# A change to a kernel

A Trainium2 kernel in raw Bass. Each change is traced through the code before it is run; then its result is given, and at the end why.

## The inputs

The reference program's inputs, by name, type and shape:

~~~text
L0_attn_a_hidden_states: float32 [2, 1024, 128]
L0_attn_a_norm_w: float32 [128]
L0_attn_a_W_in: float32 [128, 512]
L0_attn_a_conv_w: float32 [256, 1, 4]
L0_attn_a_W_x: float32 [256, 96]
L0_attn_a_W_dt: float32 [64, 256]
L0_attn_a_b_dt: float32 [256]
L0_attn_a_A_log: float32 [256, 16]
L0_attn_a_D_param: float32 [256]
L0_attn_a_W_out: float32 [256, 128]
L0_attn_b_W_query: float32 [128, 128]
L0_attn_b_W_key: float32 [128, 128]
L0_attn_b_W_value: float32 [128, 128]
L0_ffn_W1: float32 [128, 512]
L0_ffn_b1: float32 [512]
L0_ffn_quantum_phases: float32 [512]
L0_ffn_quantum_weights_real: float32 [512]
L0_ffn_quantum_weights_imag: float32 [512]
L0_ffn_W2: float32 [512, 128]
L0_ffn_b2: float32 [128]
~~~

## The kernel

This version passes the check below. Parts that the changes do not touch are left out, as marked.

~~~python
from contextlib import ExitStack
import numpy as np
import concourse.bass as bass
from concourse import mybir
ALU = mybir.AluOpType
ACT = mybir.ActivationFunctionType
AX_X = mybir.AxisListType.X
F32 = mybir.dt.float32
BF16 = mybir.dt.bfloat16
P = 128
BATCH, SEQ, D = 2, 1024, 128
TILES = SEQ // P
E, NST, RANK, KCONV = 256, 16, 64, 4
EH = E // P
F = 512
FC = F // P
CH = 512
NCH = SEQ // CH
TPC = CH // P
B3 = 96
SLOTS = 4
STEPS = NST * EH
NPT = 4
QK = float(1.0 / np.sqrt(D))
LN_EPS, RMS_EPS = 1e-5, 1e-6
ROUND = 1.5 * 2.0 ** 23
TWO_PI = 2.0 * np.pi
# ... lines 28 to 31 left out
PI_LO = float(np.nextafter(np.float32(np.pi), np.float32(0)))
ATANH = (2.0000000076817575, 0.6666632164139702, 0.4002459522991947, 0.27965157756134756, 0.28157778314218707)
DA, BB, YY, SIDE = 0, 2, 3, 5
TAIL = 13
def outs(name, k):
    return [(name + "_out", k, h) for h in range(EH)]
def convolved(k, h):
    return [("x", k, h, 0), ("x", k, h, 1)]
ALONE = (
    [("norm", 0, p) for p in range(4)] + [("silu_tables", 0), ("norm", 0, 4), ("turn", 0), ("turn", 1), ("turned", 0), ("turned", 1)]
    + convolved(0, 0) + [("norm", 1, 0), ("x_out", 0, 0)] + convolved(0, 1) + [("x_out", 0, 1), ("z", 0, 0), ("z", 0, 1)] + outs("z", 0)
    + [("exp_tables", 0), ("norm", 1, 1), ("xdb", 0), ("xdb_out", 0), ("dt", 0, 0), ("dt", 0, 1), ("norm", 1, 2)] + outs("dt", 0)
    + [("norm", 1, 3), ("b3", 0), ("tail", 0, 0), ("tail", 0, 1), ("b3_out", 0), ("b3_high", 0), ("norm", 1, 4), ("b3_rest", 0)]
    + [("tail", 0, 2), ("tail", 0, 3), ("turn", 2), ("turn", 3), ("tail", 0, 4), ("b3_mid", 0), ("turned", 2), ("turned", 3)]
    + [("tail", 0, 5), ("b3_low", 0), ("tail", 0, 6), ("silu_tables", 1)] + convolved(1, 0) + [("x_out", 1, 0)] + convolved(1, 1)
    + [("x_out", 1, 1), ("z", 1, 0), ("z", 1, 1)] + outs("z", 1) + [("exp_tables", 1)] + [("tail", 0, p) for p in range(7, TAIL)]
)
BESIDE = [
    [("xdb", 1)],
    [("xdb_out", 1), ("dt", 1, 0), ("dt", 1, 1)],
    outs("dt", 1) + [("b3", 1), ("tail", 1, 0)],
    [("b3_out", 1), ("x", 2, 0, 0), ("tail", 1, 1)],
    [("b3_high", 1), ("x", 2, 0, 1), ("tail", 1, 2)],
    [("x_out", 2, 0), ("x", 2, 1, 0), ("b3_rest", 1), ("tail", 1, 3)],
    [("x", 2, 1, 1), ("b3_mid", 1), ("tail", 1, 4)],
# ... lines 57 to 81 left out
]
def side_use(step):
    name, k = step[:2]
    if name in ("turn", "xdb", "b3"):
        return [(name, k, 1)]
    if name in ("z", "dt") or name == "x" and step[3] == 0:
        return [(f"{name}{step[2]}", k, 1)]
    return []
SIDE_USES = (
    sum((side_use(s) for s in ALONE), [])
    + sum((side_use(s) for n in range(NST + 6) for s in BESIDE[n]), []) + [("out", 0, 1)]
    + sum((side_use(s) for n in range(NST + 6, 2 * NST) for s in BESIDE[n]), []) + [("out", 1, 1)]
    + [("norm2", 0, 2), ("norm3", 0, 2), ("qkv", 0, 6), ("out", 2, 1), ("out", 3, 1),
       ("norm4", 0, 2), ("norm2", 1, 2), ("norm3", 1, 2), ("qkv", 1, 6), ("norm4", 1, 2)]
)
FIRST, DONE = {}, {}
BANK, BEFORE = [], []
# ... lines 99 to 105 left out
NORMS = [("norm1", 0), ("norm1", 1), ("norm2", 0), ("norm3", 0), ("norm4", 0), ("norm2", 1), ("norm3", 1), ("norm4", 1)]
ROOTS = {n: i + min(i, 2) for i, n in enumerate(NORMS)}
FFNS = [("norm2", 0), ("norm4", 0), ("norm2", 1), ("norm4", 1)]
ADDS = [("norm1", 0), ("norm1", 1)] + FFNS
def build(nc, hidden, norm_w, w_in, conv_w, w_x, w_dt, b_dt, a_log, d_param, w_out,
          w_q, w_k, w_v, w1, b1, phases, q_real, q_imag, w2, b2, out):
    with ExitStack() as ctx:
        def sb(name, shape, dt=F32):
            return ctx.enter_context(nc.sbuf_tensor(name, shape, dt))
        def sem(name):
            return ctx.enter_context(nc.semaphore(name))
        x_tok = sb("x_tok", [P, BATCH * TILES, D])
        xn = sb("xn", [P, TILES, D])
# ... lines 119 to 129 left out
        convw_sb = sb("convw_sb", [P, E * KCONV])
# ... lines 131 to 133 left out
        a_sb = sb("a_sb", [P, EH, NST])
# ... lines 135 to 147 left out
        b3 = sb("b3", [B3, BATCH, SEQ], BF16)
        b3_mid = sb("b3_mid", [B3, CH], BF16)
        b3_rest = sb("b3_rest", [B3, CH])
# ... lines 151 to 157 left out
        rstd = sb("rstd", [P, TILES])
        rstd2 = sb("rstd2", [P, TILES])
# ... lines 160 to 178 left out
        def as_slots(t):
            return t.rearrange("p h (s t) -> p (h s) t", t=CH)
        x1 = convw_sb[:, :].rearrange("p (i d) -> p i d", d=D)
        hid, tbuf, turn = as_slots(ebuf[:, :, :]), as_slots(sbuf_[:, :, :]), as_slots(s2buf[:, :, :])
# ... lines 183 to 186 left out
        def qT(b):
            return du[:, b, 0, :]
        def kT(b):
            return du[:, b, 1, :]
        c_dram = nc.dram_tensor("c_scratch", [BATCH, NST, SEQ], F32, kind="Internal").ap()
        ps = ctx.enter_context(nc.psum_tensor("ps", [P, 8, CH], F32))
        x_loaded = [sem(f"x_loaded{b}") for b in range(BATCH)]
        mamba_w_loaded = sem("mamba_w_loaded")
        small_w_loaded = sem("small_w_loaded")
        late_w_loaded = sem("late_w_loaded")
        consts_made = sem("consts_made")
# ... lines 198 to 204 left out
        trig_done = sem("trig_done")
        a_exp = sem("a_exp")
        a_ready = sem("a_ready")
        side_filled = sem("side_filled")
        side_copied = sem("side_copied")
        var_ready = sem("var_ready")
        rstd_guess = sem("rstd_guess")
        xn_ready = sem("xn_ready")
        x_added = sem("x_added")
        wconv_ready = sem("wconv_ready")
        u_ready = sem("u_ready")
        z_ready = sem("z_ready")
        b3_high = sem("b3_high")
        b3_rest_ready = sem("b3_rest_ready")
        b3_mid_ready = sem("b3_mid_ready")
# ... lines 220 to 261 left out
            def __init__(self, eng, s):
                self.eng, self.s, self.n = eng, s, 0
            def add(self, ins):
                ins.then_inc(self.s, 1)
                self.n += 1
            def wait(self):
                self.eng.wait_ge(self.s, self.n)
            def link(self, ins):
                self.add(ins)
                self.wait()
        def is0(v):
            return isinstance(v, int) and v == 0
        x_dram = hidden.rearrange("b (t p) d -> b p t d", p=P)
        out_dram = out.rearrange("b (t p) d -> b p t d", p=P)
        def x_of(b):
            return x_tok[:, b * TILES:(b + 1) * TILES, :]
        def flat(ap):
            return ap.rearrange("p a t -> p (a t)")
        def cols(k):
            return slice(k % NCH * CH, (k % NCH + 1) * CH)
        def b3_full(k):
            return du[0:B3, k // NCH, 0, cols(k)]
        def xT_of(b):
            return xnT[:, b, KCONV - 1:]
# ... lines 286 to 289 left out
        N_SMALL, N_MAMBA, N_LATE = 5, 5, 9
        block = ctx.enter_context(nc.Block())
        @block.sync
        def _(sp):
# ... lines 294 to 298 left out
            sp.dma_start(wout_sb[:, :, :], w_out.rearrange("(p c) d -> p c d", c=EH)).then_inc(mamba_w_loaded, 16)
            sp.dma_start(convw_sb[:, :], conv_w.rearrange("e o k -> (e o k)").partition_broadcast(P)).then_inc(small_w_loaded, 16)
            sp.dma_start(a_sb[:, :, :], a_log.rearrange("(p c) n -> p c n", c=EH)).then_inc(small_w_loaded, 16)
            sp.dma_start(bdt_sb[:, :], b_dt.rearrange("(p c) -> p c", c=EH)).then_inc(small_w_loaded, 16)
            sp.dma_start(dpar_sb[:, :], d_param.rearrange("(p c) -> p c", c=EH)).then_inc(small_w_loaded, 16)
            sp.dma_start(theta[:, :], phases.rearrange("(p c) -> p c", c=FC)).then_inc(small_w_loaded, 16)
            sp.dma_start(x_of(1), x_dram[1]).then_inc(x_loaded[1], 16)
            for dst, src in ((b1_sb, b1), (wr_sb, q_real), (wi_sb, q_imag)):
                sp.dma_start(dst[:, :], src.rearrange("(p c) -> p c", c=FC)).then_inc(late_w_loaded, 16)
            sp.dma_start(b2_sb[:, :], b2.partition_broadcast(P)).then_inc(late_w_loaded, 16)
            sp.dma_start(w1_sb[:, :], w1).then_inc(late_w_loaded, 16)
            sp.dma_start(w2_sb[:, :, :], w2.rearrange("(p c) d -> p c d", c=FC)).then_inc(late_w_loaded, 16)
            for dst, src in ((wq_sb, w_q), (wk_sb, w_k), (wv_sb, w_v)):
                sp.dma_start(dst[:, :], src).then_inc(late_w_loaded, 16)
            for q in range(BATCH * NCH):
                b, c = q // NCH, q % NCH
# ... lines 315 to 328 left out
        def _(pool):
            chain = Chain(pool, pool_chain)
            g = nc.gpsimd
            g.memset(two[:, :], 2.0).then_inc(consts_made, 1)
            chain.link(g.memset(ident[:, :], 0.0))
            g.affine_select(out=ident[:, :], in_=ident[:, :], compare_op=ALU.not_equal, fill=1.0, base=0,
                            pattern=[[-1, P]], channel_multiplier=1).then_inc(consts_made, 1)
            chain.link(g.memset(wb3_sb[:, :, :], 0.0))
            pool.wait_ge(mamba_w_loaded, 16 * N_MAMBA)
            for part in range(3):
                ins = g.tensor_copy(wb3_sb[:, :, 32 * part:32 * part + NST], wx_sb[:, :, RANK:RANK + NST])
            ins.then_inc(wb3_ready, 1)
            chain.link(g.memset(bsel[:, :, :], 0.0))
            for part in range(3):
                ins = g.affine_select(out=bsel[:, :, :], in_=bsel[:, :, :], compare_op=ALU.not_equal, fill=1.0,
                                      base=-32 * part, pattern=[[-1, NST], [0, P]], channel_multiplier=1)
                if part < 2:
                    chain.link(ins)
            ins.then_inc(consts_made, 1)
            def products(q, i, r):
                k = i * (2 * NPT) + (q * STEPS + 2 * r)
                c_row = flat(c_all[:, bass.ds(i * NPT + r, 1), :])
                for h in range(EH):
                    if h == 0 and r % 2 == 0:
                        pool.wait_ge(c_loaded, i * 32 + (16 * (q * NST // 2 + r // 2 + 1)))
                    pool.wait_ge(h_ready, k + (h + 1))
                    if not (q == 0 and is0(i) and r < 2):
                        pool.wait_ge(y_added, k + (h + 1 - SLOTS))
                    if not isinstance(i, int):
                        pool.nop(nofuse=True)
                    sl = (2 * r + h) % SLOTS
                    g.tensor_tensor(prod[:, sl, :], hs[:, sl, :], c_row, ALU.mult).then_inc(prod_ready, 1)
            def key_tile(J, col, first):
                if not first:
                    pool.wait_ge(scores_ready, J)
                if not isinstance(J, int):
                    pool.nop(nofuse=True)
                g.tensor_copy(kstat[:, :], kT(0)[:, bass.ds(col, P)]).then_inc(kstat_ready, 1)
            def add_bias(norm):
                pool.wait_ge(xn_ready, 2 * NORMS.index(norm) + 2)
                b = norm[1]
                g.tensor_tensor(x_of(b), x_of(b), b2_sb[:, :].unsqueeze(1).to_broadcast([P, TILES, D]), ALU.add)\
                    .then_inc(x_added, 1)
            def ffn(ffns):
                for norm in ffns:
                    for v in range(8):
                        U = 8 * FFNS.index(norm) + v
                        sl = U % SLOTS
                        pool.wait_ge(whole_ready, U + 1)
                        g.tensor_tensor(jbuf[:, sl, :], turn[:, sl, :], jbuf[:, sl, :], ALU.subtract).then_inc(part_ready, 1)
            def step(name, k, *args):
                if name == "tail" and k >= NCH and args[0] == 12:
                    b = k // NCH
                    pool.wait_ge(delta_ready, k - NCH + 1)
                    g.tensor_tensor(du[:, b, :, cols(k)], delta[:, b, :, cols(k)], u[:, b, :, cols(k)], ALU.mult).then_inc(du_ready, 1)
            def beside(n):
                for st in BESIDE[n]:
                    step(*st)
            def add_ln(b):
                pool.wait_ge(xn_ready, 2 * b + 2)
                g.tensor_tensor(x_of(b), x_of(b), x1, ALU.add).then_inc(x_added, 1)
            add_ln(0)
            add_ln(1)
            for q in range(NCH):
                for n in range(NST):
                    products(q, n // NPT, n % NPT)
                    beside(NST * q + n)
            add_bias(FFNS[0])
            ffn(FFNS[0:1])
            pool.wait_ge(side_copied, DONE["qkv", 0])
            key_tile(0, 0, True)
            for q in range(NCH, 2 * NCH):
                def tile(i, first):
                    J = i + (q - NCH) * NPT
                    for r in range(NPT):
                        products(q, i, r)
                        if r == 1 and not (q == 2 * NCH - 1 and first == "last"):
                            key_tile(J + 1, i * P + ((q - NCH) * NPT * P + P), False)
# ... lines 407 to 416 left out
        def _(act):
            chain = Chain(act, act_chain)
            s = nc.scalar
            def exp_tables():
                s.preload_act_table_set("natural_log_exp_and_others")
            def silu_sin_tables():
                s.preload_act_table_set("silu_and_others")
            def root(m):
                act.wait_ge(var_ready, m + 1)
                chain.link(s.activation(lnv[:, :], var_eps[:, :], ACT.Ln))
                s.activation(rstd0[:, :], lnv[:, :], ACT.Exp, scale=-0.5).then_inc(rstd_guess, 1)
            def copy_out(use, dsts, rows=P, bias=None, func=None):
                for t, dst in enumerate(dsts):
                    w = FIRST[use] + t
                    act.wait_ge(side_filled, w + 1)
                    src = ps[0:rows, BANK[w], :]
                    if func is not None:
                        s.activation(dst, src, func).then_inc(side_copied, 1)
                    elif bias is None:
                        s.copy(dst, src).then_inc(side_copied, 1)
                    else:
                        s.activation(dst, src, ACT.Identity, bias=bias).then_inc(side_copied, 1)
            def halves(ap):
                return [ap[:, t * CH:(t + 1) * CH] for t in range(2)]
            def norm_copies(norm):
                copy_out(norm, halves(xT_of(norm[1])))
            def step(name, k, *args):
                b = k // NCH
                if name == "norm":
                    if args[0] in (1, 3):
                        root(ROOTS["norm1", k] + args[0] // 2)
                elif name == "turned":
                    copy_out(("turn", k), [xT_of(b)[:, cols(k)]])
                elif name in ("x_out", "z_out"):
                    h = args[0]
                    copy_out((f"{name[0]}{h}", k), [(u if name == "x_out" else zs)[:, b, h, cols(k)]], func=ACT.Silu if k < NCH else None)
                elif name == "silu_tables":
                    silu_sin_tables()
                elif name == "exp_tables":
                    exp_tables()
                elif name == "silu":
                    act.wait_ge(side_copied, DONE["x1", k + 1])
                    silu_sin_tables()
                    s.activation(u[:, b, :, :], u[:, b, :, :], ACT.Silu).then_inc(u_ready, 1)
                    exp_tables()
                elif name == "xdb_out":
                    if k >= NCH:
                        act.wait_ge(c_stored, 16 * (k - NCH + 1))
                    copy_out(("xdb", k), [xdb[:, cols(k)]], rows=RANK + 2 * NST)
                elif name == "dt_out":
                    h = args[0]
                    if k >= NCH:
                        act.wait_ge(du_ready, k - NCH + 1)
                    copy_out((f"dt{h}", k), [ebuf[:, h, cols(k)]], bias=bdt_sb[:, h:h + 1])
                elif name == "b3_out":
                    copy_out(("b3", k), [b3_full(k)], rows=B3)
                elif name == "b3_high":
                    act.wait_ge(side_copied, DONE["b3", k])
                    s.copy(b3[:, b, cols(k)], b3_full(k)).then_inc(b3_high, 1)
                elif name == "b3_mid":
                    act.wait_ge(b3_rest_ready, k + 1)
                    s.copy(b3[32:64, b, cols(k)], b3_rest[32:64, :]).then_inc(b3_mid_ready, 1)
                    s.copy(b3_mid[64:96, :], b3_rest[64:96, :]).then_inc(b3_mid_ready, 1)
                elif name == "tail":
                    softplus(k, *args)
            def softplus(k, p):
# ... lines 483 to 493 left out
                elif p == 3:
                    chain.wait()
                    s.activation(sbuf_[:, :, lo:hi], sbuf_[:, :, lo:hi], ACT.Exp, scale=-1.0).then_inc(e_ready, 1)
                elif p == 5:
                    act.wait_ge(s_ready, k + 1)
                    s.activation(s2buf[:, :, lo:hi], sbuf_[:, :, lo:hi], ACT.Square).then_inc(s2_ready, 1)
            def beside(n):
                for st in BESIDE[n]:
                    step(*st)
            def decays(q, i, r):
                b, c = q // NCH, q % NCH
                k = i * (2 * NPT) + (q * STEPS + 2 * r)
                for h in range(EH):
                    if not (q == 0 and is0(i) and r == 0):
                        act.wait_ge(h_ready, k + (h - 1))
                    s.activation(ps[:, DA + h, :], delta[:, b, h, c * CH:(c + 1) * CH], ACT.Exp,
                                 scale=a_sb[:, h, bass.ds(i * NPT + r, 1)]).then_inc(dA_ready, 1)
                    if c == 0 and not (is0(i) and r == 0):
                        sl = (2 * r + h - 2) % SLOTS
                        s.copy(state[:, bass.ds(i * (2 * NPT) + (2 * r + h - 2), 1)], hs[:, sl, CH - 1:CH])
            def last_states(q):
                for j in range(STEPS - 2, STEPS):
                    act.wait_ge(h_ready, q * STEPS + j + 1)
                    chain.add(s.copy(state[:, j:j + 1], hs[:, j % SLOTS, CH - 1:CH]))
            def mamba_out(q):
                copy_out(("out", q), [y2[:, 0, :]])
            def ffn(ffns):
# ... lines 521 to 524 left out
                def evict(norm, v):
                    U = 8 * FFNS.index(norm) + v
                    act.wait_ge(hid_in_psum, U + 1)
                    if U >= SLOTS:
                        act.wait_ge(q_ready, U - SLOTS + 1)
                    s.activation(hid[:, U % SLOTS, :], ps[:, 5 + v % 2, :], ACT.Identity,
                                 bias=b1_sb[:, v % FC:v % FC + 1]).then_inc(hid_ready, 1)
                def turns(norm, v):
                    U = 8 * FFNS.index(norm) + v
                    act.wait_ge(arg_ready, U + 1)
                    s.activation(turn[:, U % SLOTS, :], tbuf[:, U % SLOTS, :], ACT.Identity, bias=rho_turns[:, v % FC:v % FC + 1],
                                 scale=INV_2PI).then_inc(turns_ready, 1)
                def sine(norm, v):
                    U = 8 * FFNS.index(norm) + v
                    act.wait_ge(part_ready, U + 1)
                    s.activation(sn[:, U % SLOTS, :], jbuf[:, U % SLOTS, :], ACT.Sin, scale=2 * PI_LO).then_inc(sin_ready, 1)
                def relu(norm, v):
                    U = 8 * FFNS.index(norm) + v
                    act.wait_ge(q_ready, U + 1)
                    s.activation(act_sb[:, U % SLOTS, :], act_sb[:, U % SLOTS, :], ACT.Relu).then_inc(act_ready, 1)
# ... lines 545 to 554 left out
            def qkv_copies(b):
                copy_out(("qkv", b), halves(qT(b)) + halves(kT(b)) + [flat(vt[:, 4 * t:4 * t + 4, :]) for t in range(2)])
            def probabilities(J, par, bank, reuse):
                act.wait_ge(negm_ready, J + 1)
                if reuse:
                    act.wait_ge(pT_in_psum, (J - reuse) * 2 + 2)
                    act.wait_ge(rinv_ready, J - reuse + 1)
                s.activation(pm[:, par, :], flat(ps[:, bank:bank + 2, :]), ACT.Exp, bias=negm[:, par:par + 1],
                             scale=QK, accum_out=rsum[:, par:par + 1]).then_inc(probs_ready, 1)
            def pT_copy(J, par, low, high, reuse):
                act.wait_ge(pT_in_psum, J * 2 + 1)
                if reuse:
                    act.wait_ge(attn_out, J - reuse + 1)
                s.copy(flat(pT[:, par, 0:4, :]), ps[:, low, :]).then_inc(pT_low, 1)
                if high is not None:
                    act.wait_ge(pT_in_psum, J * 2 + 2)
                    s.copy(flat(pT[:, par, 4:8, :]), ps[:, high, :]).then_inc(pT_high, 1)
            silu_sin_tables()
            act.wait_ge(trig_args, 1)
            s.activation(trig[:, 4:6, :], trig[:, 0:2, :], ACT.Sin).then_inc(trig_done, 1)
            exp_tables()
            act.wait_ge(small_w_loaded, 16 * N_SMALL)
            s.activation(a_sb[:, :, :], a_sb[:, :, :], ACT.Exp).then_inc(a_exp, 1)
            act.wait_ge(consts_made, 3)
            for st in ALONE:
                step(*st)
            act.wait_ge(a_ready, 1)
            for q in range(NCH):
                act.wait_ge(du_ready, q + 1)
                for n in range(NST):
# ... lines 585 to 597 left out
            for q in range(NCH, 2 * NCH):
                act.wait_ge(du_ready, q + 1)
                def tile(i, first, first_tile):
                    J = i + (q - NCH) * NPT
                    for r in range(NPT):
                        if r == 2:
                            probabilities(J, 0, SIDE, 0 if first else 1)
                        decays(q, i, r)
                        if q > NCH and first_tile and r == 0:
                            last_states(q - 1)
                        if r == 3:
                            pT_copy(J, 0, SIDE, SIDE + 1, 0 if first else 1)
# ... lines 610 to 625 left out
            with act.Fori(0, TILES // 2 - 1) as i:
                for par in range(2):
                    J = i * 2 + (TILES + par)
# ... lines 629 to 636 left out
        def _(dve):
            chain = Chain(dve, dve_chain)
            v_ = nc.vector
            def newton_step(m, dst):
                dve.wait_ge(rstd_guess, m + 1)
                chain.link(v_.tensor_tensor(newton[:, :], rstd0[:, :], rstd0[:, :], ALU.mult))
                chain.link(v_.tensor_tensor(newton[:, :], newton[:, :], var_eps[:, :], ALU.mult))
                chain.link(v_.tensor_scalar(newton[:, :], newton[:, :], -0.5, 1.5, ALU.mult, ALU.add))
                chain.link(v_.tensor_tensor(dst[:, :], rstd0[:, :], newton[:, :], ALU.mult))
            def moments(b):
                xb = x_of(b)
                for t in range(TILES):
                    chain.add(v_.bn_stats(stats[:, t, :], xb[:, t, :]))
                chain.wait()
                for t in range(TILES):
                    chain.add(v_.bn_aggr(mv[:, t, :], stats[:, t, :]))
                chain.wait()
                v_.tensor_scalar(var_eps[:, :], mv[:, :, 1], LN_EPS, None, ALU.add).then_inc(var_ready, 1)
            def normalise(b, dst, scale, signal):
                for t in range(TILES):
                    ins = v_.tensor_scalar(dst[:, t, :], x_of(b)[:, t, :], mv[:, t, 0:1], scale[:, t:t + 1],
                                           ALU.subtract, ALU.mult)
                    if signal and t % 4 == 3:
                        ins.then_inc(xn_ready, 1)
            def layer_norm(norm):
                moments(norm[1])
                newton_step(ROOTS[norm], rstd)
                normalise(norm[1], xn, rstd, True)
            def norm_step(b, p):
                m = ROOTS["norm1", b]
                if p == 0:
                    dve.wait_ge(x_loaded[b], 16)
                    moments(b)
                elif p == 2:
                    newton_step(m, rstd)
                    chain.link(v_.tensor_tensor(newton[:, :], rstd[:, :], rstd[:, :], ALU.mult))
                    chain.link(v_.tensor_tensor(newton[:, :], newton[:, :], mv[:, :, 1], ALU.mult))
                    v_.tensor_scalar(var_eps[:, :], newton[:, :], RMS_EPS, None, ALU.add).then_inc(var_ready, 1)
                elif p == 3:
                    dve.wait_ge(*((x_added, 1) if b else (wconv_ready, 1)))
                    normalise(b, x1, rstd, False)
                elif p == 4:
                    newton_step(m + 1, rstd2)
                    chain.link(v_.tensor_tensor(rstd2[:, :], rstd2[:, :], rstd[:, :], ALU.mult))
                    normalise(b, xn, rstd2, True)
            def step(name, k, *args):
                b = k // NCH
                if name == "norm":
                    norm_step(k, *args)
                elif name == "b3_rest":
                    dve.wait_ge(b3_high, k + 1)
                    if k:
                        dve.wait_ge(b3_ready, k)
                    v_.tensor_tensor(b3_rest[:, :], b3_full(k), b3[:, b, cols(k)], ALU.subtract).then_inc(b3_rest_ready, 1)
                elif name == "b3_low":
                    dve.wait_ge(b3_mid_ready, 2 * k + 2)
                    v_.tensor_tensor(b3[64:96, b, cols(k)], b3_rest[64:96, :], b3_mid[64:96, :], ALU.subtract).then_inc(b3_ready, 1)
                elif name == "tail":
                    softplus(k, *args)
            def softplus(k, p):
                b, lo, hi = k // NCH, cols(k).start, cols(k).stop
                def cut(t):
                    return t[:, :, lo:hi]
# ... lines 700 to 727 left out
            def beside(n):
                for st in BESIDE[n]:
                    step(*st)
            def drive(q, i, r):
                b, c = q // NCH, q % NCH
                for h in range(EH):
                    if h == 0:
                        dve.wait_ge(B_ready, i * NPT + (q * NST + r + 1))
                    if not (q == 0 and is0(i) and r < 2):
                        dve.wait_ge(h_ready, i * (2 * NPT) + (q * STEPS + 2 * r + h + 1 - SLOTS))
                    v_.tensor_tensor(dbu[:, (2 * r + h) % SLOTS, :], ps[:, BB, :], du[:, b, h, c * CH:(c + 1) * CH], ALU.mult)\
                        .then_inc(dbu_ready, 1)
            def scan(q, i, r):
                c = q % NCH
                k = i * (2 * NPT) + (q * STEPS + 2 * r)
                for h in range(EH):
                    sl = (2 * r + h) % SLOTS
                    dve.wait_ge(dbu_ready, k + (h + 1))
                    dve.wait_ge(dA_ready, k + (h + 1))
                    if not (q == 0 and is0(i) and r < 2):
                        dve.wait_ge(prod_ready, k + (h + 1 - SLOTS))
                    initial = 0.0 if c == 0 else state[:, bass.ds(i * (2 * NPT) + (2 * r + h), 1)]
                    v_.tensor_tensor_scan(hs[:, sl, :], ps[:, DA + h, :], dbu[:, sl, :], initial, ALU.mult, ALU.add)\
                        .then_inc(h_ready, 1)
            def first_drive(q):
                dve.wait_ge(du_ready, q + 1)
                drive(q, 0, 0)
            def scan_state(q, i, r):
                if not (isinstance(i, int) and i * NPT + r == NST - 1):
                    drive(q, i + (r + 1) // NPT, (r + 1) % NPT)
                scan(q, i, r)
            def gate(q):
                b, c = q // NCH, q % NCH
                dve.wait_ge(y_added, STEPS * (q + 1))
                if q >= NCH:
                    dve.wait_ge(z_ready, 1)
                for h in range(EH):
                    v_.tensor_tensor(y2[:, h, :], ps[:, YY + h, :], zs[:, b, h, c * CH:(c + 1) * CH], ALU.mult).then_inc(y2_ready, 1)
            def add_mamba(q):
                b, c = q // NCH, q % NCH
                dve.wait_ge(side_copied, DONE["out", q])
                dve.wait_ge(x_added, b + 1)
                xs = flat(x_of(b)[:, TPC * c:TPC * (c + 1), :])
                chain.link(v_.tensor_tensor(xs, y2[:, 0, :], xs, ALU.add))
            def ffn(ffns):
                units = [(norm, v) for norm in ffns for v in range(8)]
                def arg(norm, v):
                    U = 8 * FFNS.index(norm) + v
                    sl, f = U % SLOTS, v % FC
                    dve.wait_ge(hid_ready, U + 1)
                    v_.tensor_scalar(tbuf[:, sl, :], hid[:, sl, :], 0.1, theta[:, f:f + 1], ALU.mult, ALU.add).then_inc(sum_ready, 1)
                def arg_less_theta(norm, v):
                    U = 8 * FFNS.index(norm) + v
                    sl, f = U % SLOTS, v % FC
                    dve.wait_ge(sum_ready, U + 1)
                    v_.tensor_scalar(tbuf[:, sl, :], tbuf[:, sl, :], theta[:, f:f + 1], None, ALU.subtract).then_inc(arg_ready, 1)
                def whole_turns(norm, v):
                    U = 8 * FFNS.index(norm) + v
                    sl = U % SLOTS
                    dve.wait_ge(turns_ready, U + 1)
                    v_.tensor_scalar(jbuf[:, sl, :], turn[:, sl, :], ROUND, ROUND, ALU.add, ALU.subtract).then_inc(whole_ready, 1)
                def quantum(norm, v):
                    U = 8 * FFNS.index(norm) + v
                    sl, f = U % SLOTS, v % FC
                    dve.wait_ge(sin_ready, U + 1)
                    if U >= SLOTS:
                        dve.wait_ge(act_used, U - SLOTS + 1)
                    v_.scalar_tensor_tensor(act_sb[:, sl, :], sn[:, sl, :], coef[:, f:f + 1], hid[:, sl, :], ALU.mult, ALU.add)\
                        .then_inc(q_ready, 1)
                def add_out(norm, t):
                    fi = FFNS.index(norm)
                    dve.wait_ge(act_used, fi * 8 + 4 * t + 4)
                    dve.wait_ge(x_added, ADDS.index(norm) + 1)
                    xs = flat(x_of(norm[1])[:, 4 * t:4 * t + 4, :])
                    v_.tensor_tensor(xs, ps[:, 7 if t == 0 else 0, :], xs, ALU.add).then_inc(out_read, 1)
# ... lines 803 to 818 left out
            def row_max(J, par, bank):
                dve.wait_ge(scores_ready, J + 1)
                v_.tensor_reduce(mx[:, par:par + 1], flat(ps[:, bank:bank + 2, :]), AX_X, ALU.max).then_inc(mx_ready, 1)
                dve.wait_ge(mx_ready, J + 1)
                v_.tensor_scalar(negm[:, par:par + 1], mx[:, par:par + 1], -QK, None, ALU.mult).then_inc(negm_ready, 1)
            def invert_sum(J, par, reuse):
                dve.wait_ge(probs_ready, J + 1)
                if reuse:
                    dve.wait_ge(attn_added, J - reuse + 1)
                v_.reciprocal(rinv[:, par:par + 1], rsum[:, par:par + 1]).then_inc(rinv_ready, 1)
            def add_attention(J, par, bank):
                dve.wait_ge(rinv_ready, J + 1)
                dve.wait_ge(attn_out, J + 1)
                xs = flat(x_tok[:, bass.ds(J, 1), :])
                v_.scalar_tensor_tensor(xs, ps[:, bank, 0:D], rinv[:, par:par + 1], xs, ALU.mult, ALU.add).then_inc(attn_added, 1)
            v_.memset(xnT[:, :, 0:KCONV - 1], 0.0)
            dve.wait_ge(mamba_w_loaded, 16 * N_MAMBA)
            v_.tensor_scalar(win_sb[:, :], win_sb[:, :], normw_sb[:, :], None, ALU.mult).then_inc(win_scaled, 1)
            step(*ALONE[0])
            dve.wait_ge(small_w_loaded, 16 * N_SMALL)
            dve.wait_ge(win_scaled, 1)
            for tap in range(KCONV):
                ins = v_.tensor_tensor(wconv[:, tap, :], win_sb[:, 0:E], convw_sb[:, tap::KCONV], ALU.mult)
            ins.then_inc(wconv_ready, 1)
            kk, r = trig[:, 2, :], trig[:, 3, :]
            chain.link(v_.tensor_scalar(kk, theta[:, :], INV_2PI, ROUND, ALU.mult, ALU.add))
            chain.link(v_.tensor_scalar(kk, kk, ROUND, None, ALU.subtract))
            chain.link(v_.scalar_tensor_tensor(r, kk, -C1, theta[:, :], ALU.mult, ALU.add))
            chain.link(v_.scalar_tensor_tensor(r, kk, -C2, r, ALU.mult, ALU.add))
            chain.link(v_.scalar_tensor_tensor(rho[:, :], kk, -C3, r, ALU.mult, ALU.add))
            chain.link(v_.tensor_scalar(kk, rho[:, :], np.pi / 2, None, ALU.add))
            chain.link(v_.tensor_scalar(r, kk, np.pi, -TWO_PI, ALU.is_gt, ALU.mult))
            chain.link(v_.tensor_tensor(kk, kk, r, ALU.add))
            chain.add(v_.tensor_scalar(rho_turns[:, :], rho[:, :], INV_2PI, None, ALU.mult))
            chain.add(v_.tensor_scalar(trig[:, 0, :], rho[:, :], PI_LO, -PI_LO, ALU.min, ALU.max))
            v_.tensor_scalar(trig[:, 1, :], kk, PI_LO, -PI_LO, ALU.min, ALU.max).then_inc(trig_args, 1)
            dve.wait_ge(a_exp, 1)
            v_.tensor_scalar(a_sb[:, :, :], a_sb[:, :, :], -1.0, None, ALU.mult).then_inc(a_ready, 1)
            for st in ALONE[1:6]:
                step(*st)
            dve.wait_ge(consts_made, 2)
            for h in range(EH):
                v_.tensor_scalar(diag_d[:, h, :], ident[:, :], dpar_sb[:, h:h + 1], None, ALU.mult).then_inc(diag_ready, 1)
            dve.wait_ge(late_w_loaded, 16 * N_LATE)
            dve.wait_ge(trig_done, 1)
            chain.link(v_.tensor_tensor(trig[:, 6, :], trig[:, 5, :], wr_sb[:, :], ALU.mult))
            chain.link(v_.tensor_tensor(trig[:, 7, :], trig[:, 4, :], wi_sb[:, :], ALU.mult))
            chain.link(v_.tensor_tensor(trig[:, 6, :], trig[:, 6, :], trig[:, 7, :], ALU.add))
            chain.link(v_.tensor_tensor(trig[:, 6, :], trig[:, 6, :], wi_sb[:, :], ALU.mult))
            chain.link(v_.tensor_scalar(coef[:, :], trig[:, 6, :], 0.1, None, ALU.mult))
            for st in ALONE[6:]:
                step(*st)
            first_drive(0)
            for q in range(NCH):
                for n in range(NST):
                    scan_state(q, n // NPT, n % NPT)
                    beside(NST * q + n)
# ... lines 876 to 887 left out
            for q in range(NCH, 2 * NCH):
                def tile(i, first, first_tile, last):
                    J = i + (q - NCH) * NPT
                    for r in range(NPT):
                        scan_state(q, NST // NPT - 1 if last else i, r)
                        if q > NCH and first_tile and r == 1:
                            gate(q - 1)
                        if r == 1:
                            row_max(J, 0, SIDE)
                        if r == 2 and not first:
                            add_attention(J - 1, 0, SIDE + 2)
                        if r == 3:
                            invert_sum(J, 0, 0 if first else 1)
# ... lines 901 to 915 left out
            layer_norm(("norm3", 1))
            def turned(J, par):
                dve.wait_ge(pT_in_psum, J * 2 + 2)
                dve.wait_ge(attn_out, J - 1)
                v_.tensor_copy(flat(pT[:, par, 4:8, :]), ps[:, 5, :]).then_inc(pT_high, 1)
                invert_sum(J, par, 2)
            for par in range(2):
                row_max(TILES + par, par, 2 * par)
            with dve.Fori(0, TILES // 2 - 1) as i:
                for par in range(2):
                    J = i * 2 + (TILES + par)
# ... lines 927 to 936 left out
        def _(pe):
            mm = nc.tensor.matmul
            def side_bank(use, t):
                w = FIRST[use] + t
                if BEFORE[w]:
                    pe.wait_ge(side_copied, BEFORE[w])
                return BANK[w]
            def turn_tokens(norm):
                for t in range(2):
                    pe.wait_ge(xn_ready, 2 * NORMS.index(norm) + t + 1)
                    bank = side_bank(norm, t)
                    for i in range(4):
                        ins = nc.tensor.transpose(ps[:, bank, i * P:(i + 1) * P], xn[:, 4 * t + i, :], ident[:, :])
                    ins.then_inc(side_filled, 1)
            def step(name, k, *args):
                b, c = k // NCH, k % NCH
                if name == "turn":
                    pe.wait_ge(xn_ready, NCH * NORMS.index(("norm1", b)) + c + 1)
                    bank = side_bank((name, k), 0)
                    for i in range(TPC):
                        ins = nc.tensor.transpose(ps[:, bank, i * P:(i + 1) * P], xn[:, TPC * c + i, :], ident[:, :])
                    ins.then_inc(side_filled, 1)
                elif name == "x":
                    h, part = args
                    use = (f"x{h}", k)
                    if h == 0 and part == 0:
                        pe.wait_ge(side_copied, DONE["turn", k])
                    bank = BANK[FIRST[use]] if part else side_bank(use, 0)
                    for tap in (2 * part, 2 * part + 1):
                        ins = mm(ps[:, bank, :], wconv_v[:, tap, h, :], xnT[:, b, tap + c * CH:tap + (c + 1) * CH],
                                 start=(tap == 0), stop=(tap == KCONV - 1))
                    if part:
                        ins.then_inc(side_filled, 1)
                elif name == "z":
                    h = args[0]
                    mm(ps[:, side_bank((f"z{h}", k), 0), :], win_v[:, 1, h, :], xT_of(b)[:, cols(k)], start=True, stop=True)\
                        .then_inc(side_filled, 1)
                elif name in ("xdb", "b3"):
                    if name == "xdb":
                        pe.wait_ge(*((u_ready, 1) if k >= NCH else (side_copied, DONE["x1", k])))
                    elif k == 0:
                        pe.wait_ge(wb3_ready, 1)
                    w, rows = (wx_sb, RANK + 2 * NST) if name == "xdb" else (wb3_sb, B3)
                    bank = side_bank((name, k), 0)
                    for h in range(EH):
                        ins = mm(ps[0:rows, bank, :], w[:, h, :], u[:, b, h, cols(k)], start=(h == 0), stop=(h == EH - 1))
                    ins.then_inc(side_filled, 1)
                elif name == "dt":
                    h = args[0]
                    if h == 0:
                        pe.wait_ge(side_copied, DONE["xdb", k])
                    mm(ps[:, side_bank((f"dt{h}", k), 0), :], wdt_v[:, h, :], xdb[0:RANK, cols(k)], start=True, stop=True)\
                        .then_inc(side_filled, 1)
            def beside(n):
                for st in BESIDE[n]:
                    step(*st)
            def b_row(q, i, r):
                b, c = q // NCH, q % NCH
                if not (q == 0 and is0(i) and r == 0):
                    pe.wait_ge(dbu_ready, i * (2 * NPT) + (q * STEPS + 2 * r))
                mm(ps[:, BB, :], flat(bsel[:, bass.ds(i * NPT + r, 1), :]), b3[:, b, c * CH:(c + 1) * CH],
                   start=True, stop=True).then_inc(B_ready, 1)
            def y_sum(q, i, r):
                for h in range(EH):
                    pe.wait_ge(prod_ready, i * (2 * NPT) + (q * STEPS + 2 * r + h + 1))
                    mm(ps[:, YY + h, :], ident[:, :], prod[:, (2 * r + h) % SLOTS, :], start=is0(i) and r == 0, stop=True,
                       skip_group_check=True).then_inc(y_added, 1)
            def y_of_u(q, h):
                b, c = q // NCH, q % NCH
                mm(ps[:, YY + h, :], diag_d[:, h, :], u[:, b, h, c * CH:(c + 1) * CH], start=False, stop=True, skip_group_check=True)
# ... lines 1007 to 1027 left out
            def project_y(q):
                pe.wait_ge(y2_ready, EH * (q + 1))
                if q >= NCH:
                    pe.wait_ge(attn_added, (q - NCH + 1) * NPT)
                bank = side_bank(("out", q), 0)
                for i in range(TPC):
                    for h in range(EH):
                        ins = mm(ps[:, bank, i * D:(i + 1) * D], y2[:, h, i * P:(i + 1) * P], wout_sb[:, h, :],
                                 start=(h == 0), stop=(h == EH - 1), skip_group_check=True)
                ins.then_inc(side_filled, 1)
            def ffn(ffns):
                units = [(norm, v) for norm in ffns for v in range(8)]
                def up(norm, v):
                    U = 8 * FFNS.index(norm) + v
                    f, t = v % FC, v // FC
                    if U >= 2:
                        pe.wait_ge(hid_ready, U - 1)
                    mm(ps[:, 5 + v % 2, :], w1_v[:, f, :], xT_of(norm[1])[:, t * CH:(t + 1) * CH], start=True, stop=True)\
                        .then_inc(hid_in_psum, 1)
                def down(norm, v):
                    fi = FFNS.index(norm)
                    U = 8 * fi + v
                    f, t = v % FC, v // FC
                    pe.wait_ge(act_ready, U + 1)
                    if f == 0 and fi:
                        pe.wait_ge(out_read, 2 * fi + t - 1)
                    for i in range(TPC):
                        ins = mm(ps[:, 7 if t == 0 else 0, i * D:(i + 1) * D], act_sb[:, U % SLOTS, i * P:(i + 1) * P], w2_sb[:, f, :],
                                 start=(f == 0 and i == 0), stop=(f == FC - 1), skip_group_check=True)
                    ins.then_inc(act_used, 1)
# ... lines 1058 to 1065 left out
            def qkv(b):
                pe.wait_ge(side_copied, DONE["norm3", b])
                for j, w in enumerate((wq_sb, wk_sb)):
                    for t in range(2):
                        mm(ps[:, side_bank(("qkv", b), 2 * j + t), :], w[:, :], xT_of(b)[:, t * CH:(t + 1) * CH],
                           start=True, stop=True).then_inc(side_filled, 1)
                for t in range(2):
                    bank = side_bank(("qkv", b), 4 + t)
                    for i in range(4):
                        ins = mm(ps[:, bank, i * D:(i + 1) * D], xT_of(b)[:, (4 * t + i) * P:(4 * t + i + 1) * P], wv_sb[:, :],
                                 start=True, stop=True, skip_group_check=True)
                    ins.then_inc(side_filled, 1)
            def scores(kt, b, bank):
                for t in range(2):
                    ins = mm(ps[:, bank + t, :], kt, qT(b)[:, t * CH:(t + 1) * CH], start=True, stop=True)
                ins.then_inc(scores_ready, 1)
            def turn_probs(J, par, banks, reuse):
                pe.wait_ge(probs_ready, J + 1)
                for t in range(2):
                    if reuse:
                        pe.wait_ge(pT_low if t == 0 else pT_high, J)
                    for i in range(4):
                        ins = nc.tensor.transpose(ps[:, banks + t, i * P:(i + 1) * P], pm[:, par, (4 * t + i) * P:(4 * t + i + 1) * P], ident[:, :])
                    ins.then_inc(pT_in_psum, 1)
            def p_v(J, par, bank, reuse):
                pe.wait_ge(pT_low, J + 1)
                pe.wait_ge(pT_high, J + 1)
                if reuse == 1:
                    pe.wait_ge(rinv_ready, J + 1)
                elif reuse:
                    pe.wait_ge(attn_added, J - reuse + 1)
                for i in range(TILES):
                    ins = mm(ps[:, bank, 0:D], pT[:, par, i, :], vt[:, i, :], start=(i == 0), stop=(i == TILES - 1))
                ins.then_inc(attn_out, 1)
            pe.wait_ge(consts_made, 2)
            pe.wait_ge(mamba_w_loaded, 16 * N_MAMBA)
            pe.wait_ge(win_scaled, 1)
            pe.wait_ge(wconv_ready, 1)
            for st in ALONE:
                step(*st)
            pe.wait_ge(consts_made, 3)
            pe.wait_ge(diag_ready, EH)
            for q in range(NCH):
                for n in range(NST):
                    scan_state(q, n // NPT, n % NPT)
# ... lines 1111 to 1120 left out
            for q in range(NCH, 2 * NCH):
                def tile(i, first, first_tile):
                    J = i + (q - NCH) * NPT
# ... lines 1124 to 1150 left out
            def scores1(j):
                if j >= 2:
                    pe.wait_ge(probs_ready, TILES + j - 1)
                scores(kT(1)[:, j * P:(j + 1) * P], 1, 2 * (j % 2))
# ... lines 1155 to 1163 left out
_INS = ['L0_attn_a_hidden_states', 'L0_attn_a_norm_w', 'L0_attn_a_W_in', 'L0_attn_a_conv_w', 'L0_attn_a_W_x',
# ... lines 1165 to 1167 left out
_OUTS = [((BATCH, SEQ, D), 'float32')]
def kernel(**inputs):
# ... lines 1170 to 1173 left out
    for name in _INS:
        a = np.ascontiguousarray(inputs[name])
        arrays[f"in_{name}_dram"] = a
        args.append(nc.dram_tensor(f"in_{name}_dram", a.shape, mybir.dt.from_np(a.dtype), kind="ExternalInput").ap())
    for i, (shape, dtype) in enumerate(_OUTS):
        args.append(nc.dram_tensor(f"out_{i}_dram", shape, mybir.dt.from_np(np.dtype(dtype)), kind="ExternalOutput").ap())
# ... lines 1180 to 1183 left out
~~~

## The check

Each version is built for the chip and then run in the instruction-level simulator with its race detector on. The run must end, and the outputs must be finite and agree with the reference within bounds. A version can fail by a data race, a semaphore race, a deadlock, NaN or inf, wrong values, a read of memory that it has not written, or a refusal by the build. The simulator fills memory that was never written with NaN and refuses most reads of bytes that still belong to an earlier tile.

## Change 1, to the kernel above

~~~diff
--- before.py
+++ after.py
@@ -37,11 +37,12 @@
     return [(name + "_out", k, h) for h in range(EH)]
 def convolved(k, h):
     return [("x", k, h, 0), ("x", k, h, 1)]
+NORM_FIRST = [("norm", 0, p) for p in range(5)]
+TURN_FIRST = [("turn", 0), ("turn", 1), ("turned", 0), ("turned", 1), ("norm", 0, 5)]
 ALONE = (
-    [("norm", 0, p) for p in range(4)] + [("silu_tables", 0), ("norm", 0, 4), ("turn", 0), ("turn", 1), ("turned", 0), ("turned", 1)]
-    + convolved(0, 0) + [("norm", 1, 0), ("x_out", 0, 0)] + convolved(0, 1) + [("x_out", 0, 1), ("z", 0, 0), ("z", 0, 1)] + outs("z", 0)
+    convolved(0, 0) + [("norm", 1, 0), ("x_out", 0, 0)] + convolved(0, 1) + [("x_out", 0, 1), ("z", 0, 0), ("z", 0, 1)] + outs("z", 0)
     + [("exp_tables", 0), ("norm", 1, 1), ("xdb", 0), ("xdb_out", 0), ("dt", 0, 0), ("dt", 0, 1), ("norm", 1, 2)] + outs("dt", 0)
-    + [("norm", 1, 3), ("b3", 0), ("tail", 0, 0), ("tail", 0, 1), ("b3_out", 0), ("b3_high", 0), ("norm", 1, 4), ("b3_rest", 0)]
+    + [("norm", 1, 3), ("b3", 0), ("tail", 0, 0), ("norm", 1, 4), ("tail", 0, 1), ("b3_out", 0), ("b3_high", 0), ("b3_rest", 0), ("norm", 1, 5)]
     + [("tail", 0, 2), ("tail", 0, 3), ("turn", 2), ("turn", 3), ("tail", 0, 4), ("b3_mid", 0), ("turned", 2), ("turned", 3)]
     + [("tail", 0, 5), ("b3_low", 0), ("tail", 0, 6), ("silu_tables", 1)] + convolved(1, 0) + [("x_out", 1, 0)] + convolved(1, 1)
     + [("x_out", 1, 1), ("z", 1, 0), ("z", 1, 1)] + outs("z", 1) + [("exp_tables", 1)] + [("tail", 0, p) for p in range(7, TAIL)]
@@ -88,7 +89,7 @@
         return [(f"{name}{step[2]}", k, 1)]
     return []
 SIDE_USES = (
-    sum((side_use(s) for s in ALONE), [])
+    sum((side_use(s) for s in TURN_FIRST + ALONE), [])
     + sum((side_use(s) for n in range(NST + 6) for s in BESIDE[n]), []) + [("out", 0, 1)]
     + sum((side_use(s) for n in range(NST + 6, 2 * NST) for s in BESIDE[n]), []) + [("out", 1, 1)]
     + [("norm2", 0, 2), ("norm3", 0, 2), ("qkv", 0, 6), ("out", 2, 1), ("out", 3, 1),
@@ -569,13 +570,17 @@
                 if high is not None:
                     act.wait_ge(pT_in_psum, J * 2 + 2)
                     s.copy(flat(pT[:, par, 4:8, :]), ps[:, high, :]).then_inc(pT_high, 1)
+            exp_tables()
+            act.wait_ge(consts_made, 1)
+            for st in NORM_FIRST:
+                step(*st)
+            act.wait_ge(small_w_loaded, 16 * N_SMALL)
+            s.activation(a_sb[:, :, :], a_sb[:, :, :], ACT.Exp).then_inc(a_exp, 1)
             silu_sin_tables()
+            for st in TURN_FIRST:
+                step(*st)
             act.wait_ge(trig_args, 1)
             s.activation(trig[:, 4:6, :], trig[:, 0:2, :], ACT.Sin).then_inc(trig_done, 1)
-            exp_tables()
-            act.wait_ge(small_w_loaded, 16 * N_SMALL)
-            s.activation(a_sb[:, :, :], a_sb[:, :, :], ACT.Exp).then_inc(a_exp, 1)
-            act.wait_ge(consts_made, 3)
             for st in ALONE:
                 step(*st)
             act.wait_ge(a_ready, 1)
@@ -672,7 +677,7 @@
                     chain.link(v_.tensor_tensor(newton[:, :], rstd[:, :], rstd[:, :], ALU.mult))
                     chain.link(v_.tensor_tensor(newton[:, :], newton[:, :], mv[:, :, 1], ALU.mult))
                     v_.tensor_scalar(var_eps[:, :], newton[:, :], RMS_EPS, None, ALU.add).then_inc(var_ready, 1)
-                elif p == 3:
+                elif p == 5:
                     dve.wait_ge(*((x_added, 1) if b else (wconv_ready, 1)))
                     normalise(b, x1, rstd, False)
                 elif p == 4:
@@ -834,12 +839,14 @@
             v_.memset(xnT[:, :, 0:KCONV - 1], 0.0)
             dve.wait_ge(mamba_w_loaded, 16 * N_MAMBA)
             v_.tensor_scalar(win_sb[:, :], win_sb[:, :], normw_sb[:, :], None, ALU.mult).then_inc(win_scaled, 1)
-            step(*ALONE[0])
+            step(*NORM_FIRST[0])
             dve.wait_ge(small_w_loaded, 16 * N_SMALL)
             dve.wait_ge(win_scaled, 1)
             for tap in range(KCONV):
                 ins = v_.tensor_tensor(wconv[:, tap, :], win_sb[:, 0:E], convw_sb[:, tap::KCONV], ALU.mult)
             ins.then_inc(wconv_ready, 1)
+            for st in NORM_FIRST[1:] + TURN_FIRST:
+                step(*st)
             kk, r = trig[:, 2, :], trig[:, 3, :]
             chain.link(v_.tensor_scalar(kk, theta[:, :], INV_2PI, ROUND, ALU.mult, ALU.add))
             chain.link(v_.tensor_scalar(kk, kk, ROUND, None, ALU.subtract))
@@ -854,8 +861,6 @@
             v_.tensor_scalar(trig[:, 1, :], kk, PI_LO, -PI_LO, ALU.min, ALU.max).then_inc(trig_args, 1)
             dve.wait_ge(a_exp, 1)
             v_.tensor_scalar(a_sb[:, :, :], a_sb[:, :, :], -1.0, None, ALU.mult).then_inc(a_ready, 1)
-            for st in ALONE[1:6]:
-                step(*st)
             dve.wait_ge(consts_made, 2)
             for h in range(EH):
                 v_.tensor_scalar(diag_d[:, h, :], ident[:, :], dpar_sb[:, h:h + 1], None, ALU.mult).then_inc(diag_ready, 1)
@@ -866,7 +871,7 @@
             chain.link(v_.tensor_tensor(trig[:, 6, :], trig[:, 6, :], trig[:, 7, :], ALU.add))
             chain.link(v_.tensor_tensor(trig[:, 6, :], trig[:, 6, :], wi_sb[:, :], ALU.mult))
             chain.link(v_.tensor_scalar(coef[:, :], trig[:, 6, :], 0.1, None, ALU.mult))
-            for st in ALONE[6:]:
+            for st in ALONE:
                 step(*st)
             first_drive(0)
             for q in range(NCH):
@@ -1101,7 +1106,7 @@
             pe.wait_ge(mamba_w_loaded, 16 * N_MAMBA)
             pe.wait_ge(win_scaled, 1)
             pe.wait_ge(wconv_ready, 1)
-            for st in ALONE:
+            for st in TURN_FIRST + ALONE:
                 step(*st)
             pe.wait_ge(consts_made, 3)
             pe.wait_ge(diag_ready, EH)
~~~

### Trace

1. The diff, in order.
- Schedule lists: `NORM_FIRST` holds ("norm",0,0..4). `TURN_FIRST` holds turn 0 and 1, turned 0 and 1, then ("norm",0,5). Both leave `ALONE`. Inside `ALONE`, ("norm",1,4) moves before ("tail",0,1), and ("norm",1,5) follows ("b3_rest",0).
- `SIDE_USES` is built from `TURN_FIRST + ALONE` (tables FIRST, DONE, BANK, BEFORE).
- Scalar queue: exp tables, `consts_made` 1, `NORM_FIRST`, the `a_sb` Exp, silu tables, `TURN_FIRST`, the Sin, `ALONE`. The `consts_made` 3 wait goes.
- `norm_step`: the write of `x1` (bytes of `convw_sb`) moves from p == 3 to p == 5, so it now follows p == 4 (`xn`, `xn_ready`).
- Vector queue: `NORM_FIRST[0]`, `wconv`, the rest of `NORM_FIRST`, `TURN_FIRST`, then the trig block, then all of `ALONE`.
- Tensor queue: `TURN_FIRST + ALONE`.

2. Side bank numbering. Do the use numbers still match the execution order? `side_use` gives entries only for turn, xdb, b3, z, dt and the first part of x. The old list began turn 0, turn 1, x0 0, x1 0, z0, z1. The new concatenation gives turn 0, turn 1 from `TURN_FIRST`, then x0 0 and so on. The norm and tail moves add no entries. The sequence is identical, and the Tensor and Scalar queues follow it.

3. Scalar order against the Vector queue, as a possible deadlock.
- Vector p0 waits `x_loaded[0]` 16 and raises `var_ready` to 1. Scalar p1 is `root(0)`, waiting `var_ready` 1, and raises `rstd_guess` to 1.
- Vector p2 waits `rstd_guess` 1 and raises `var_ready` to 2. Scalar p3 is `root(1)`, giving `rstd_guess` 2. Vector p4 waits for 2.
- Between Vector p0 and p2 lie `small_w_loaded` and `win_scaled` 1, both met without Scalar. The sync queue posts its loads unconditionally as printed.
- Scalar next does the `a_sb` Exp and the turned copies, which wait on `side_filled` 1 and 2. Tensor supplies those after `xn_ready` 1 and 2, raised in Vector p4. The Sin waits `trig_args` 1, which Vector reaches after `TURN_FIRST` without needing the Sin. No cycle.

4. The lowered constant wait. Do the printed Scalar steps need the third constant? The third increment covers `bsel`, read by Tensor in `b_row` behind its own `pe.wait_ge(consts_made, 3)`. The first covers `two`, for which 1 is kept. `ident` is not a Scalar operand in printed lines. Pool increments `consts_made` in queue order, and the skill's PSUM page calls the GpSimd queue strict FIFO; a `chain.link` on the `ident` memset also stands between the first two increments. Parts of Scalar softplus are left out, but nothing printed there names `bsel`.

5. Table sets. `root` uses Ln and Exp, the `a_sb` line uses Exp, and all run after `exp_tables()`. The Sin runs after `silu_sin_tables()`, and the turned copies use a plain copy. `ALONE` then runs x_out and z_out with Silu while the silu set is still chosen, until ("exp_tables",0). This matches.

6. Reuse of `xn` by batch 1. Vector ("norm",1,4) rewrites `xn`, which Tensor read for turn 0 and 1. It waits `rstd_guess` 4, which Scalar raises in `root(3)` at ("norm",1,3), behind the turned copies that waited `side_filled` 1 and 2. Those increments sit on the last transposes. The rewrite is therefore ordered.

7. Write of `x1` for batch 0 against the older contents. p5 does `dve.wait_ge(*((x_added, 1) if b else (wconv_ready, 1)))`, so b = 0 waits `wconv_ready` 1, attached to the last of four tap instructions that read `convw_sb`. `rstd` was produced through `chain.link`, and p4 changes only `rstd2`, `newton` and `xn`. `mv` keeps batch 0's values until ("norm",1,0). The inputs of the write are sound.

8. Readers of `x1`. Pool runs `add_ln(0)`:
`pool.wait_ge(xn_ready, 2 * b + 2)` then `g.tensor_tensor(x_of(b), x_of(b), x1, ALU.add).then_inc(x_added, 1)`.
What does `xn_ready` 2 promise now?
- `normalise(b, xn, rstd2, True)` increments at t = 3 and t = 7, giving 1 and 2 within p4.
- Formerly the eight `x1` writes of p3 stood ahead of p4 on the Vector queue, so value 2 came after them.
- Now the eight `x1` writes of ("norm",0,5) are issued after the t = 7 write of `xn`, and `normalise(b, x1, rstd, False)` posts no semaphore.
- With `xn_ready` at 2, Pool may read `x1` tiles 0 to 7 while Vector writes them.

9. Does another Pool wait close that gap? Before `add_ln(0)` Pool waits on `mamba_w_loaded`, its own chain and then `xn_ready` 2. None comes from Vector after p4. In the other direction, Vector's p5 for b = 0 waits only `wconv_ready`, raised by Vector itself. Nothing orders the pair either way. A second conflict lies in the same place: p5 reads `x_of(0)[:, t, :]` while Pool's add writes all of `x_of(0)` in place. If Pool came first it would add convolution weights and p5 would normalise altered rows.

10. Batch 1. p4 raises `xn_ready` to 3 and 4. `add_ln(1)` waits for 4 and reads `x1`; p5 comes later, behind tail 0,1 and b3_rest. It waits `x_added` 1, which orders it only after `add_ln(0)`'s read. `add_ln(1)` is again unordered with p5, with the gap widened by the intervening steps. `add_ln(1)` could use batch 0's `x1`, a wrong-value risk that arises later than the first race.

11. Batch 1 as a deadlock question. p5's `x_added` 1 needs `add_ln(0)`, which needs only `xn_ready` 2, already present. Turn 2 and 3 need `xn_ready` 3 and 4, raised in p4. ("b3_rest",0) waits `b3_high` 1 from Scalar, whose b3_out follows Tensor's b3. Nothing there waits on p5.

12. Weighing. Steps 2 to 7 and 11 find ordered accesses and no cycle. Steps 8 to 10 find Vector's `x1` write and Pool's `x1` read unordered, together with Vector's read and Pool's write of `x_of(b)`. This missing order holds on every schedule and is met first in batch 0; wrong values depend on timing and would follow it. The forecast is a data race on `convw_sb` or `x_tok` between Vector's p == 5 step and Pool's `add_ln`.

Verdict before the run: it fails with a data race (chance of passing: 3 in 100).

### Result

The version failed with a data race.

~~~text
RaceCondition: Single-core race (core 0)
READ(convw_sb) without proper synchronization with prior op WRITE(convw_sb) which is DVE instruction #44, but this READ is only synchronized with DVE instructions through #43.
Prior Instruction I-2010 : DVE TensorScalarPtr wait:S[wconv_ready]>=1 out=[dt.float32@convw_sb_set:[[1024, 128], [1, 128]]] in=[dt.float32@x_tok_set:[[2048, 128], [1, 128]], dt.float32@mv_set:[[16, 128], [1, 1]], dt.float32@rstd_set:[[8, 128], [1, 1]]] op0=AluOpType.subtract reverse0=False op1=AluOpType.mult reverse1=False apply_transpose=False is_tensor_scalar_addr=False is_scalar_tensor_tensor=False is_tensor_tensor_scan=False negate_second_output=False 
Current Instruction I-206 :  PL TensorTensor wait:S[xn_ready]>=2 out=[dt.float32@x_tok_set:[[2048, 128], [1, 1024]]] in=[dt.float32@x_tok_set:[[2048, 128], [1, 1024]], dt.float32@convw_sb_set:[[1024, 128], [1, 1024]]] op=AluOpType.add  update:S[x_added]++1
~~~

## Trying a fix

Step 8 found it: I-2010, DVE #44, is a p == 5 write of `convw_sb` through `x1`; I-206 is `add_ln(0)`, ordered only through #43 by `xn_ready` 2. Pool needs a completion count from p == 5, for both batches; a new semaphore leaves `xn_ready` counts alone.

~~~diff
--- before.py
+++ after.py
@@ -212,4 +212,5 @@
         rstd_guess = sem("rstd_guess")
         xn_ready = sem("xn_ready")
+        x1_made = sem("x1_made")
         x_added = sem("x_added")
         wconv_ready = sem("wconv_ready")
@@ -387,5 +388,5 @@
                     step(*st)
             def add_ln(b):
-                pool.wait_ge(xn_ready, 2 * b + 2)
+                pool.wait_ge(x1_made, b + 1)
                 g.tensor_tensor(x_of(b), x_of(b), x1, ALU.add).then_inc(x_added, 1)
             add_ln(0)
@@ -664,4 +665,5 @@
                     if signal and t % 4 == 3:
                         ins.then_inc(xn_ready, 1)
+                return ins
             def layer_norm(norm):
                 moments(norm[1])
@@ -680,5 +682,5 @@
                 elif p == 5:
                     dve.wait_ge(*((x_added, 1) if b else (wconv_ready, 1)))
-                    normalise(b, x1, rstd, False)
+                    normalise(b, x1, rstd, False).then_inc(x1_made, 1)
                 elif p == 4:
                     newton_step(m + 1, rstd2)
~~~

The last of the eight `x1` writes posts `x1_made`, so each `add_ln` follows Vector's writes of `x1` and reads of `x_of(b)`. Batch 1's p == 5 still waits `x_added` 1, which needs only `x1_made` 1, so no cycle appears. One semaphore is added. The remaining risk is a second fault hidden by the first, most likely around the lowered `consts_made` wait or left-out softplus lines; a pass is likely. Chance of passing: 85 in 100.

The patched version passed the check.

The run confirms that the message is gone and that no hidden fault showed, the `consts_made` risk included; the patched version was not run on a chip. The patch cures the fault: Pool waits for the last `x1` tile of each batch. Dropping Pool's `xn_ready` wait loses no order, since p == 5 follows p == 4 on Vector. The new schedule stays whole. The forecast's softplus doubt rested on left-out lines.

## Why change 1 failed

The deciding rule, from the Trainium skill's overview, is that engines run in parallel and are ordered only by semaphores. On Vector's in-order queue a count covers the compute work up to the compute instruction that carries its increment, not what follows it. Before the change p == 3 preceded p == 4 on the Vector queue, so `xn_ready` 2 also covered `x1`. A chip would be exposed too: Pool could add convolution weights or half-written rows (not run).

The trace in hindsight. The forecast was right. Step 8 decided it, and step 9 ruled out any other Pool wait. One sentence is too broad: step 7 closes with "The inputs of the write are sound", which holds for `rstd` and `mv` but not for `x_of(0)`, whose unordered rewrite by Pool step 9 itself finds. Steps 8 and 10 hold. The conflict on `x_tok` in step 9 and the batch 1 gap in step 10 were not reported; both follow from the printed lines, and the patched version closes both with `x1_made` 1 and 2. Step 2 rested on the left-out lines that fill `FIRST`, `DONE`, `BANK` and `BEFORE`, step 3 partly on left-out sync loads, and step 4 on partly left-out softplus. The patched version keeps the new schedule and passed, which settles those doubts and the deadlock question of step 11 for the simulator only.

To carry over. When a step moves behind another on one engine, list every semaphore whose value used to imply that the moved reads and writes were finished, and check each consumer on other engines that relied on it.
